# A change to a kernel

A Trainium2 kernel in Tile for eight cores. Each change is traced through the code before it is run; then its result is given, and at the end why.

## The inputs

From the reference program:

~~~python
kernel_name = 'mk_seq_postln_d1_jaxref_r4_2a0948'
_drawn_inputs = setup_float32
def setup_float32(seed: int=0):
    np.random.seed(seed)
    _w = jnp.asarray
    def _L0_attn_setup():
        import jax, jax.numpy as jnp
        import numpy as np
        N_EMBD = 256
        N_HEAD = 16
        HEAD_DIM = N_EMBD // N_HEAD
        ROPE_BASE = 10000.0
        def _apply_rotary(x, cos, sin):
            x1, x2 = (x[..., 0::2], x[..., 1::2])
            return jnp.concatenate([x1 * cos - x2 * sin, x1 * sin + x2 * cos], axis=-1)
        key = jax.random.key(0)
        k1, k2, k3, k4 = jax.random.split(key, 4)
        B, T, C = (4, 256, N_EMBD)
        x = jax.random.normal(k1, (B, T, C), dtype=jnp.float32)
        Wqkv = jax.random.normal(k2, (C, 3 * C), dtype=jnp.float32) * (1.0 / np.sqrt(C))
        Wproj = jax.random.normal(k3, (C, C), dtype=jnp.float32) * (1.0 / np.sqrt(C))
        cascade_w = jnp.ones((N_HEAD - 1,), dtype=jnp.float32) * 0.1
        return {'x': x, 'Wqkv': Wqkv, 'Wproj': Wproj, 'cascade_w': cascade_w}
    _L0_attn_in = _L0_attn_setup()
    def _L0_ffn_setup():
        import jax, jax.numpy as jnp
        import numpy as np
        B, S, H, I, E = (2, 1024, 256, 128, 8)
        key = jax.random.key(0)
        ks = jax.random.split(key, 5)
        scale_h = 1.0 / np.sqrt(H)
        scale_i = 1.0 / np.sqrt(I)
        return {'hidden_states': jax.random.normal(ks[0], (B, S, H), dtype=jnp.float32), 'gate_w': jax.random.normal(ks[1], (E, H), dtype=jnp.float32) * scale_h, 'w_gate': jax.random.normal(ks[2], (E, I, H), dtype=jnp.float32) * scale_h, 'w_up': jax.random.normal(ks[3], (E, I, H), dtype=jnp.float32) * scale_h, 'w_down': jax.random.normal(ks[4], (E, H, I), dtype=jnp.float32) * scale_i}
    _L0_ffn_in = _L0_ffn_setup()
    _d = {'L0_attn_x': _L0_attn_in['x'], 'L0_attn_Wqkv': _L0_attn_in['Wqkv'], 'L0_attn_Wproj': _L0_attn_in['Wproj'], 'L0_attn_cascade_w': _L0_attn_in['cascade_w'], 'L0_ffn_gate_w': _L0_ffn_in['gate_w'], 'L0_ffn_w_gate': _L0_ffn_in['w_gate'], 'L0_ffn_w_up': _L0_ffn_in['w_up'], 'L0_ffn_w_down': _L0_ffn_in['w_down']}
    _x0 = _d['L0_attn_x']
    _d['L0_attn_x'] = jax.random.normal(jax.random.fold_in(jax.random.key(0), 1), (16, 1024, 256), dtype=_x0.dtype)
    del _x0
    return _d
def setup_float32(seed=0):
    import zlib
    import numpy as np
    out = dict(_drawn_inputs(seed))
    spreads = {'L0_attn_cascade_w': (0.10000000149011612, 0.2)}
    factors = {}
    for name, (base, spread) in spreads.items():
        noise = np.random.default_rng([zlib.crc32(name.encode()), seed]).standard_normal(out[name].shape)
        drawn = base * np.exp(spread * noise) if base else spread * noise
        out[name] = jnp.asarray(drawn.astype(out[name].dtype))
    for name, factor in factors.items():
        out[name] = (out[name] * factor).astype(out[name].dtype)
    return out
def setup_inputs():
    return {k: jnp.asarray(v).astype(jnp.bfloat16) for k, v in setup_float32(0).items()}
~~~

## The kernel

This version passes the check below.

~~~python
import numpy as np
import ml_dtypes
import concourse.bass as bass
import concourse.tile as tile
from concourse.kernels.custom_comms.operand import get_peer_info
from concourse.libnrt import ArmIdentity
from concourse import mybir
BF = mybir.dt.bfloat16
F32 = mybir.dt.float32
ACT = mybir.ActivationFunctionType
ALU = mybir.AluOpType
AX = mybir.AxisListType
PSUM = bass.MemoryType.PSUM
_BY_LOGICAL = {a.logical: a for a in (ArmIdentity(k, n=128) for k in range(128))}
T = 1024
H = 16
NB = 2
NT = 16
NE = 8
OFF = {0: 0, 1: 1024, 7: 1920, 2: 2048, 6: 2816, 3: 3072, 5: 3712, 4: 4096}
EW = 4608
UNITS = [
    (0, 1024, [(0, 0, 512), (0, 512, 512)]),
    (1024, 1024, [(1, 0, 512), (1, 512, 384), (7, 0, 128)]),
    (2048, 1024, [(2, 0, 512), (2, 512, 256), (6, 0, 256)]),
    (3072, 1024, [(3, 0, 512), (3, 512, 128), (5, 0, 384)]),
    (4096, 512, [(4, 0, 512)]),
]
def input_shard_spec():
    return {"L0_attn_x": (("core_a", "core_b", "hbm"), None, None)}
def _tables():
    import jax.numpy as jnp
    inv = 1.0 / 10000.0 ** (jnp.arange(0, 16, 2, dtype=jnp.float32) / 16)
    t = jnp.arange(T, dtype=jnp.float32)
    tab = np.zeros((4, 4, 4, 8, T), np.float32)
    for h in range(H):
        fr = jnp.outer(t, inv * (10000.0 ** (h / H)))
        c = np.asarray(jnp.cos(fr)).T
        s = np.asarray(jnp.sin(fr)).T
        i, g = divmod(h, 4)
        tab[i, g, 0], tab[i, g, 1], tab[i, g, 2], tab[i, g, 3] = c, s, -s, c
    return np.ascontiguousarray(tab.reshape(4, 128, T).transpose(1, 0, 2))
def _consts():
    ident = np.eye(128, dtype=np.float32)
    p = np.arange(128)
    g, r, j = p // 32, (p // 8) % 4, p % 8
    R = (
        (g[:, None] == g[None, :])
        & (j[:, None] == j[None, :])
        & (r[:, None] % 2 == r[None, :] % 2)
    ).astype(np.float32)
    gm = (g[:, None] == np.arange(4)[None, :]).astype(np.float32)
    rank = np.tile((8 - np.arange(8))[None, :], (128, 1)).astype(np.float32)
    return np.concatenate([ident, R, gm, rank], axis=1)
def kernel(tc, ins, outs):
    nc = tc.nc
    x, wqkv, wproj, cw = ins["L0_attn_x"], ins["L0_attn_Wqkv"], ins["L0_attn_Wproj"], ins["L0_attn_cascade_w"]
    gate_w, w_gate, w_up, w_down = ins["L0_ffn_gate_w"], ins["L0_ffn_w_gate"], ins["L0_ffn_w_up"], ins["L0_ffn_w_down"]
    out = outs[0]
    tab_d = nc.inline_tensor(_tables().reshape(128, 4 * T), name="ropetab")
    con_d = nc.inline_tensor(_consts(), name="consts")
    from contextlib import ExitStack
    es = ExitStack()
    cst = es.enter_context(tc.tile_pool(name="cst", bufs=1))
    x_tok = cst.tile([128, NT, 256], BF, name="x_tok")
    attn = cst.tile([128, NT, 256], BF, name="attn")
    ident = cst.tile([128, 128], BF, name="ident")
    graw = cst.tile([8, 256], BF, name="graw")
    grawf = cst.tile([8, 256], F32, name="grawf")
    sel = cst.tile([8, NE, 128], BF, name="sel")
    Rm = cst.tile([128, 128], BF, name="Rm")
    con = cst.tile([128, 128 + 128 + 4 + 8], F32, name="con")
    gmask = con[:, 256:260]
    rank = con[:, 260:268]
    wp_sb = cst.tile([128, 2, 256], BF, name="wp_sb")
    gwT = cst.tile([128, 2, NE], BF, name="gwT")
    wgT = cst.tile([128, 2, NE, 128], BF, name="wgT")
    wuT = cst.tile([128, 2, NE, 128], BF, name="wuT")
    wdT = cst.tile([128, NE, 256], BF, name="wdT")
    wb = cst.tile([128, 16], F32, name="wb")
    xT = cst.tile([128, 2, NB * T], BF, name="xT")
    nc.sync.dma_start_transpose(out=xT[:, 0, 0:T], in_=x[0, :, 0:128])
    nc.sync.dma_start_transpose(out=xT[:, 1, 0:T], in_=x[0, :, 128:256])
    ps = ExitStack()
    ps_s = ps.enter_context(tc.tile_pool(name="ps_s", bufs=3, space=PSUM))
    ps_p = ps.enter_context(tc.tile_pool(name="ps_p", bufs=1, space=PSUM))
    ps_g = ps.enter_context(tc.tile_pool(name="ps_g", bufs=1, space=PSUM))
    sa = es.enter_context(tc.tile_pool(name="sa", bufs=2))
    x1 = [cst.tile([128, 4, 256], F32, name=f"x1_{c}") for c in range(4)]
    xsT = [cst.tile([128, 2, 512], BF, name=f"xsT{c}") for c in range(4)]
    nmT = [cst.tile([8, 512], BF, name=f"nmT{c}") for c in range(4)]
    def S32(shape):
        n = int(np.prod(shape))
        t_ = ps_s.tile([128, T], F32, name="S")[:, 0:n]
        return t_ if len(shape) == 1 else t_.rearrange("p (a c) -> p a c", a=shape[0])
    def S16():
        return ps_s.tile([128, 8, 128], BF, name="S")[:]
    def norm_coeffs(mv, k):
        vt = sa.tile([128, 8], F32, name="vt")[:, 0:k]
        it = sa.tile([128, 8], mybir.dt.int32, name="it")[:, 0:k]
        r = sa.tile([128, 8], F32, name="r")[:, 0:k]
        t_ = sa.tile([128, 8], F32, name="t_")[:, 0:k]
        nm = sa.tile([128, 8], F32, name="nm")[:, 0:k]
        nc.vector.tensor_scalar(vt, mv[:, 0:k, 1], 1e-5, None, ALU.add)
        nc.vector.tensor_scalar(it, vt.bitcast(mybir.dt.int32), 1, None, ALU.logical_shift_right)
        nc.vector.tensor_scalar(it, it, -1, 0x5F3759DF, ALU.mult, ALU.add)
        y0 = it.bitcast(F32)
        for _ in range(3):
            nc.vector.tensor_tensor(t_, y0, y0, ALU.mult)
            nc.vector.scalar_tensor_tensor(t_, t_, -0.5, vt, ALU.mult, ALU.mult)
            nc.vector.scalar_tensor_tensor(r, t_, 1.5, y0, ALU.add, ALU.mult)
            y0 = r
        nc.vector.scalar_tensor_tensor(nm, mv[:, 0:k, 0], -1.0, r, ALU.mult, ALU.mult)
        return r, nm
    def stage_a(c):
        y = x1[c][:]
        st6 = sa.tile([128, 4, 6], F32, name="st6")
        mv = sa.tile([128, 4, 2], F32, name="mv")
        pa = S16()
        for m in range(4):
            for kc in range(2):
                nc.tensor.transpose(pa[:, kc * 4 + m, :], attn[:, c * 4 + m, kc * 128 : (kc + 1) * 128], ident[:])
        aT = sa.tile([128, 8, 128], BF, name="aT")
        nc.scalar.copy(aT[:], pa)
        yield
        pb = S32([4, 256])
        for m in range(4):
            for kc in range(2):
                nc.tensor.matmul(pb[:, m, :], aT[:, kc * 4 + m, :], wp_sb[:, kc, :], start=kc == 0, stop=kc == 1)
        nc.vector.tensor_tensor(y, pb, x_tok[:, c * 4 : c * 4 + 4, :], ALU.add)
        for m in range(4):
            nc.vector.bn_stats(st6[:, m, :], y[:, m, :])
            nc.vector.bn_aggr(mv[:, m, :], st6[:, m, :])
        r, nm = norm_coeffs(mv, 4)
        hl = sa.tile([128, 2, 4, 256], BF, name="hl")
        for m in range(4):
            nc.scalar.activation(y[:, m, :], y[:, m, :], ACT.Identity, bias=nm[:, m : m + 1], scale=r[:, m : m + 1])
            nc.gpsimd.tensor_copy(hl[:, 0, m, :], y[:, m, :])
            nc.vector.tensor_tensor(hl[:, 1, m, :], y[:, m, :], hl[:, 0, m, :], ALU.subtract)
        yield
        xf = sa.tile([128, 2, 8, 128], BF, name="xf")
        for d in range(2):
            pc = S16()
            for m in range(4):
                for kc in range(2):
                    nc.tensor.transpose(pc[:, kc * 4 + m, :], hl[:, d, m, kc * 128 : (kc + 1) * 128], ident[:])
            if d:
                nc.vector.tensor_copy(xf[:, d, :, :], pc)
            else:
                nc.scalar.copy(xf[:, d, :, :], pc)
        yield
        pd = ps_g.tile([128, 512], F32, name="gps")
        for m in range(4):
            for n, (d, kc) in enumerate(((0, 0), (0, 1), (1, 0), (1, 1))):
                nc.tensor.matmul(
                    pd[:, m * 8 : m * 8 + 8], xf[:, d, kc * 4 + m, :], gwT[:, kc, :], start=n == 0, stop=n == 3
                )
        lg = pd[:, 0:32].rearrange("p (n e) -> p n e", n=4)
        mx = sa.tile([128, 4], F32, name="mx")
        m1 = sa.tile([128, 4, NE], F32, name="m1")
        m2 = sa.tile([128, 4], F32, name="m2")
        rw = sa.tile([128, 4], F32, name="rw")
        nm_ = sa.tile([128, 4, NE], BF, name="nm_")
        nc.vector.tensor_reduce(mx[:], lg, AX.X, ALU.max)
        nc.scalar.activation(rw[:], mx[:], ACT.Tanh, scale=0.5)
        nc.vector.tensor_tensor(m1[:], lg, mx[:].unsqueeze(2).broadcast_to([128, 4, NE]), ALU.is_equal)
        nc.vector.tensor_scalar(rw[:], rw[:], 0.5, 0.5, ALU.mult, ALU.add)
        xs = sa.tile([128, 4, 256], BF, name="xs")
        for m in range(4):
            eng = nc.gpsimd if m % 2 else nc.vector
            eng.tensor_scalar(xs[:, m, :], y[:, m, :], rw[:, m : m + 1], 1.0, ALU.mult, ALU.mult)
        nc.vector.tensor_tensor(m1[:], m1[:], rank.unsqueeze(1).broadcast_to([128, 4, NE]), ALU.mult)
        nc.vector.tensor_reduce(m2[:], m1[:], AX.X, ALU.max)
        nc.vector.tensor_tensor(nm_[:], m1[:], m2[:].unsqueeze(2).broadcast_to([128, 4, NE]), ALU.not_equal)
        yield
        pa2 = S16()
        for m in range(4):
            for kc in range(2):
                nc.tensor.transpose(pa2[:, kc * 4 + m, :], xs[:, m, kc * 128 : (kc + 1) * 128], ident[:])
        nc.scalar.copy(xsT[c][:].rearrange("p k (m c) -> p (k m) c", m=4), pa2)
        pk = ps_g.tile([128, 1024], BF, name="gps")
        for m in range(4):
            nc.tensor.transpose(pk[0:8, m * 128 : (m + 1) * 128], nm_[:, m, :], ident[:])
        nc.vector.tensor_copy(nmT[c][:], pk[0:8, 0:512])
        yield
    def step(*gens):
        for g in gens:
            next(g, None)
    ga = [stage_a(c) for c in range(4)]
    with ExitStack() as at:
        ap = at.enter_context(tc.tile_pool(name="ap", bufs=1))
        ep = at.enter_context(tc.tile_pool(name="ep", bufs=4))
        e2p = at.enter_context(tc.tile_pool(name="e2p", bufs=3))
        wk = at.enter_context(tc.tile_pool(name="wk", bufs=3))
        qkp = at.enter_context(tc.tile_pool(name="qkp", bufs=4))
        tbp = at.enter_context(tc.tile_pool(name="tbp", bufs=2))
        kpp = at.enter_context(tc.tile_pool(name="kpp", bufs=1))
        kp = at.enter_context(tc.tile_pool(name="kp", bufs=3))
        wq_sb = ap.tile([128, 2, 768], BF, name="wq_sb")
        warr = ap.tile([128, 2, 2, 4, 128], BF, name="warr")
        qkt = {}
        def alloc(kind, i, b):
            key = (kind, i, b)
            if key not in qkt:
                qkt[key] = qkp.tile([128, T], BF, name=kind)
            return qkt[key]
        tabs = {}
        def load_tab(i, eng):
            tabs[i] = tbp.tile([128, T], F32, name="tab")
            eng.dma_start(out=tabs[i][:], in_=tab_d[:, i * T : (i + 1) * T])
        v_sb = ap.tile([128, H, NT, 17], BF, name="v_sb")
        expb = [ap.tile([128, 8], F32, name=f"expb{b}") for b in range(NB)]
        wtmp = ap.tile([128, 16], BF, name="wtmp")
        for qk in (1, 0):
            for kc in range(2):
                nc.scalar.dma_start(
                    out=wq_sb[:, kc, qk * 256 : (qk + 1) * 256],
                    in_=wqkv[kc * 128 : (kc + 1) * 128, qk * 256 : (qk + 1) * 256],
                )
        nc.gpsimd.dma_start(out=con[:], in_=con_d[:, :])
        load_tab(0, nc.scalar)
        nc.scalar.dma_start(
            out=wq_sb[:, :, 512:768], in_=wqkv[:, 512:768].rearrange("(k p) c -> p k c", p=128)
        )
        nc.sync.dma_start_transpose(out=xT[:, 0, T : 2 * T], in_=x[1, :, 0:128])
        nc.sync.dma_start_transpose(out=xT[:, 1, T : 2 * T], in_=x[1, :, 128:256])
        load_tab(1, nc.gpsimd)
        nc.gpsimd.dma_start(out=wtmp[:, 0:15], in_=cw[:].unsqueeze(0).broadcast_to([128, 15]))
        nc.gpsimd.dma_start(out=wp_sb[:], in_=wproj[:, :].rearrange("(k p) c -> p k c", p=128))
        nc.gpsimd.dma_start(out=graw[:], in_=gate_w[:, :])
        for b in range(NB):
            nc.gpsimd.dma_start(out=x_tok[:, b * 8 : b * 8 + 8, :], in_=x[b].rearrange("(n p) c -> p n c", p=128))
        for kc in range(2):
            for wsrc, wdst in ((w_gate, wgT), (w_up, wuT)):
                nc.sync.dma_start_transpose(
                    out=wdst[:, kc, :, :].rearrange("p e i -> p (e i)"),
                    in_=wsrc[:, :, kc * 128 : (kc + 1) * 128].rearrange("e i c -> (e i) c"),
                )
        nc.sync.dma_start_transpose(
            out=wdT[:].rearrange("p e c -> p (e c)"), in_=w_down[:, :, :].rearrange("e c i -> (e c) i")
        )
        nc.vector.tensor_copy(Rm[:], con[:, 128:256])
        nc.vector.tensor_copy(ident[:], con[:, 0:128])
        nc.gpsimd.memset(v_sb[:, :, :, 16:17], 1.0)
        nc.gpsimd.memset(sel[:], 0.0)
        nc.gpsimd.affine_select(
            out=sel[:], in_=sel[:], pattern=[[-1, NE], [0, 128]], compare_op=ALU.not_equal, fill=-1e30, base=0, channel_multiplier=1
        )
        nc.vector.tensor_scalar(wb[:, 0:15], wtmp[:, 0:15], 1.0 / T, None, ALU.mult)
        nc.vector.tensor_copy(grawf[:], graw[:])
        for kc in range(2):
            pz = ps_g.tile([128, 512], F32, name="gps")
            nc.tensor.transpose(pz[:, 0:8], grawf[:, kc * 128 : (kc + 1) * 128], con[0:8, 0:8])
            nc.vector.tensor_copy(gwT[:, kc, :], pz[:, 0:8])
        for qk in (1, 0):
            for kc in range(2):
                for d in range(2):
                    src = wq_sb[:, kc, qk * 256 : (qk + 1) * 256].rearrange("p (h j r) -> p h r j", j=8, r=2)
                    dst = warr[:, qk, kc, :, :].rearrange("p i (g r d j) -> p (i g) r d j", g=4, r=2, d=2)[:, :, :, d, :]
                    eng = nc.gpsimd if d else nc.vector
                    eng.tensor_copy(dst, src)
        def qk_mm(qk, i, b):
            ps = ps_s.tile([128, T], F32, name="S")
            for half in range(2):
                for kc in range(2):
                    nc.tensor.matmul(
                        ps[:, half * 512 : (half + 1) * 512],
                        warr[:, qk, kc, i, :],
                        xT[:, kc, b * T + half * 512 : b * T + (half + 1) * 512],
                        start=kc == 0,
                        stop=kc == 1,
                    )
            return ps
        def projq(i, b):
            ps = qk_mm(0, i, b)
            nc.vector.tensor_tensor(alloc("qP", i, b)[:], ps[:], tabs[i][:], ALU.mult)
        kprods = {}
        def projk1(i, b):
            ps = qk_mm(1, i, b)
            kprod = kpp.tile([128, T], BF, name="kprod")
            nc.vector.tensor_tensor(kprod[:], ps[:], tabs[i][:], ALU.mult)
            kprods[(i, b)] = kprod
        def projk2(i, b):
            kprod = kprods.pop((i, b))
            ps2 = ps_s.tile([128, T], F32, name="S")
            for half in range(2):
                sl = slice(half * 512, (half + 1) * 512)
                nc.tensor.matmul(ps2[:, sl], Rm[:], kprod[:, sl], start=True, stop=True)
            nc.vector.tensor_copy(alloc("kR", i, b)[:], ps2[:])
        def vproj(b, q):
            ps = ps_s.tile([128, T], F32, name="S")
            for m in range(4):
                n = b * 8 + q * 4 + m
                for kc in range(2):
                    nc.tensor.matmul(
                        ps[:, m * 256 : (m + 1) * 256],
                        xT[:, kc, n * 128 : (n + 1) * 128],
                        wq_sb[:, kc, 512:768],
                        start=kc == 0,
                        stop=kc == 1,
                    )
            n0 = b * 8 + q * 4
            nc.vector.tensor_copy(
                v_sb[:, :, n0 : n0 + 4, 0:16],
                ps[:].rearrange("p (m h d) -> p h m d", m=4, h=16),
            )
        def kmask(h, b):
            i, g = divmod(h, 4)
            km = kp.tile([128, T], BF, name="km")
            nc.gpsimd.tensor_scalar(km[:], alloc("kR", i, b)[:], gmask[:, g : g + 1], 1.0, ALU.mult, ALU.mult)
            return km
        def unit(h, b, km, E, u):
            i = h // 4
            off, w, parts = UNITS[u]
            ps = ps_s.tile([128, T], F32, name="S")
            c = 0
            for j, t0, n in parts:
                q0 = 128 * j + t0
                nc.tensor.matmul(
                    ps[:, c : c + n], km[:, j * 128 : (j + 1) * 128], qkt[("qP", i, b)][:, q0 : q0 + n], start=True, stop=True
                )
                c += n
            nc.scalar.activation(E[:, off : off + w], ps[:, 0:w], ACT.Exp, scale=0.25)
        def diag(E):
            d0 = E[:, 0:4224].rearrange("p (a b) -> p a b", b=128)[:, 0:33:8, :]
            d1 = E[:, 1920 : 1920 + 1920].rearrange("p (a b) -> p a b", b=128)[:, 0:15:7, :]
            for dd, na in ((d0, 5), (d1, 3)):
                nc.gpsimd.affine_select(
                    out=dd, in_=dd, pattern=[[0, na], [1, 128]], compare_op=ALU.is_ge, fill=0.0, base=0, channel_multiplier=-1
                )
        def trans(E):
            E2 = e2p.tile([128, EW // 128, 128], BF, name="E2")
            nc.sync.dma_start_transpose(out=E2[:], in_=E[:])
            return E2
        def chain_pv(h, b, E):
            if h == 0:
                vp = v_sb[:, h, b * 8 : (b + 1) * 8, :]
            else:
                vpt = wk.tile([128, 8, 17], BF, name="vpt")
                nc.vector.tensor_tensor(
                    vpt[:], v_sb[:, h, b * 8 : (b + 1) * 8, :], expb[b][:].unsqueeze(2).broadcast_to([128, 8, 17]), ALU.mult
                )
                vp = vpt[:]
            pv = ps_p.tile([128, 512], F32, name="pv")
            pvv = pv[:, 0:136].rearrange("p (a d) -> p a d", d=17)
            for tb in range(8):
                for j in range(tb + 1):
                    o = OFF[j] + (tb - j) * 128
                    nc.tensor.matmul(pvv[:, tb, :], E[:, o : o + 128], vp[:, j, :], start=j == 0, stop=j == tb)
            r32 = wk.tile([128, 8], F32, name="r32")
            nc.vector.reciprocal(r32[:], pvv[:, :, 16])
            rb = None
            if h < H - 1:
                rb = wk.tile([128, 8], BF, name="rb")
                nc.vector.tensor_copy(rb[:], r32[:])
            nc.vector.tensor_tensor(
                attn[:, b * 8 : (b + 1) * 8, h * 16 : (h + 1) * 16],
                pvv[:, :, 0:16],
                r32[:].unsqueeze(2).broadcast_to([128, 8, 16]),
                ALU.mult,
            )
            return rb
        def chain_g(h, b, E2, rb):
            gps = ps_g.tile([128, 512], F32, name="gps")
            for j in range(8):
                for tb in range(j, 8):
                    nc.tensor.matmul(
                        gps[:, j : j + 1], E2[:, OFF[j] // 128 + tb - j, :], rb[:, tb : tb + 1], start=tb == j, stop=tb == 7
                    )
            if h == 0:
                return gps[:, 0:8]
            gt = wk.tile([128, 8], F32, name="gt")
            nc.vector.tensor_tensor(gt[:], gps[:, 0:8], expb[b][:], ALU.mult)
            return gt[:]
        def chain_x(h, b, src):
            nc.scalar.activation(expb[b][:], src, ACT.Exp, scale=wb[:, h : h + 1])
        for b in range(NB):
            projk1(0, b)
            projq(0, b)
            projk2(0, b)
            vproj(b, 0)
            vproj(b, 1)
        LEAD = 3
        order = [(h, 0) for h in range(LEAD)]
        for h in range(H - LEAD):
            order += [(h, 1), (h + LEAD, 0)]
        order += [(h, 1) for h in range(H - LEAD, H)]
        NK = len(order)
        pos = {it: k for k, it in enumerate(order)}
        LOOK = 3
        fillers = {}
        for i in range(1, 4):
            for b in range(NB):
                k0 = pos[(4 * i, b)]
                for n, f in enumerate((projk1, projk2, projq)):
                    fillers.setdefault(k0 - 6 + 2 * n, []).append(
                        lambda f=f, i=i, b=b: f(i, b)
                    )
        chains = {}
        for k, (h, b) in enumerate(order):
            kc = k + (LOOK if h < H - 1 else 2)
            kc = max(kc, pos[(h - 1, b)] + LOOK + 1) if h == H - 1 else kc
            chains.setdefault(kc, []).append((h, b))
        a_from = max(k for k, v in chains.items() if (H - 1, 0) in v)
        st = {}
        kms = {0: kmask(*order[0])}
        for k in range(max(chains) + 1):
            As = chains.get(k, [])
            if k < NK:
                h, b = order[k]
                if k in (1, 12):
                    load_tab(2 if k == 1 else 3, nc.gpsimd)
                km = kms.pop(k)
                E = ep.tile([128, EW], BF, name="E")
                unit(h, b, km, E, 0)
            rbs = [chain_pv(A[0], A[1], st[A][0]) for A in As]
            if k < NK:
                unit(h, b, km, E, 1)
                unit(h, b, km, E, 2)
                for f in fillers.get(k, []):
                    f()
                if k + 1 < NK:
                    kms[k + 1] = kmask(*order[k + 1])
                unit(h, b, km, E, 3)
            srcs = [chain_g(A[0], A[1], st[A][1], rb) if A[0] < H - 1 else None for A, rb in zip(As, rbs)]
            if k < NK:
                unit(h, b, km, E, 4)
            for A, src in zip(As, srcs):
                if src is not None:
                    chain_x(A[0], A[1], src)
            if k < NK:
                diag(E)
                st[(h, b)] = (E, trans(E) if h < H - 1 else None)
            if k > a_from:
                step(ga[0], ga[1])
    groups = [list(range(8))]
    with ExitStack() as t1:
        tp = t1.enter_context(tc.tile_pool(name="tp", bufs=1))
        wt = t1.enter_context(tc.tile_pool(name="wt", bufs=2))
        every = tp.tile([128, 7, NT, 256], BF, name="every")
        outt = [tp.tile([128, 4, 256], BF, name=f"outt{c}") for c in range(4)]
        def moe(c):
            hh = wt.tile([128, NE, 512], BF, name="hh")
            for e in range(NE):
                gu = S32([2, 512])
                nc.tensor.matmul(gu[:, 0, :], sel[:, e, :], nmT[c][:], start=True, stop=False)
                for kc in range(2):
                    nc.tensor.matmul(gu[:, 0, :], wgT[:, kc, e, :], xsT[c][:, kc, :], start=False, stop=kc == 1)
                for kc in range(2):
                    nc.tensor.matmul(gu[:, 1, :], wuT[:, kc, e, :], xsT[c][:, kc, :], start=kc == 0, stop=kc == 1)
                sg = wt.tile([128, 512], BF, name="sg")
                nc.scalar.activation(sg[:], gu[:, 0, :], ACT.Silu)
                nc.vector.tensor_tensor(hh[:, e, :], gu[:, 1, :], sg[:], ALU.mult)
                yield
            pd = S32([4, 256])
            z = wt.tile([128, 4, 256], F32, name="z")
            st6 = wt.tile([128, 4, 6], F32, name="st6b")
            mv = wt.tile([128, 4, 2], F32, name="mvb")
            for m in range(4):
                for e in range(NE):
                    nc.tensor.matmul(
                        pd[:, m, :], hh[:, e, m * 128 : (m + 1) * 128], wdT[:, e, :], start=e == 0, stop=e == NE - 1
                    )
            for m in range(4):
                nc.vector.tensor_tensor(z[:, m, :], pd[:, m, :], x1[c][:, m, :], ALU.add)
                nc.vector.bn_stats(st6[:, m, :], z[:, m, :])
                nc.vector.bn_aggr(mv[:, m, :], st6[:, m, :])
            r, nm = norm_coeffs(mv, 4)
            for m in range(4):
                nc.scalar.activation(outt[c][:, m, :], z[:, m, :], ACT.Identity, bias=nm[:, m : m + 1], scale=r[:, m : m + 1])
            yield
        ENG = mybir.EngineType
        with tc.collective(
            replica_groups=groups, shared_outs=[every[:]], sems=4, alternate_barrier_sems=True
        ) as cc:
            def send(c):
                for arm in tc.SwitchCoreId([ENG.Pool, ENG.SP], n=128):
                    rk = arm.logical % 8
                    base = arm.logical - rk
                    if rk:
                        p = get_peer_info(arm.pa, _BY_LOGICAL[base].pa)
                        cc.remote_dma(
                            every[:, rk - 1, c * 4 : c * 4 + 4, :].rearrange("p n c -> p (n c)"),
                            outt[c][:].rearrange("p n c -> p (n c)"),
                            remote_sem=cc.sems[c],
                            pid=p.peer_pid,
                            routing_id=p.peer_routing_id,
                            dma_engine_mask=p.peer_dma_mask,
                        )
                    else:
                        if c == 0:
                            cc.wait_entry_barrier(synchronizes=[every[:]])
                        inc = sum(
                            bin(get_peer_info(_BY_LOGICAL[base + q].pa, arm.pa).peer_dma_mask).count("1")
                            for q in range(1, 8)
                        )
                        cc.wait_inc(cc.sems[c], inc, acquire=[every[:, :, c * 4 : c * 4 + 4, :]])
                        for q in range(8):
                            src = outt[c][:] if q == 0 else every[:, q - 1, c * 4 : c * 4 + 4, :]
                            nc.sync.dma_start(
                                out=out[2 * q + c // 2, (c % 2) * 512 : (c % 2) * 512 + 512, :].rearrange(
                                    "(n p) c -> p n c", p=128
                                ),
                                in_=src,
                            )
            while next(ga[0], 1) is None:
                step(ga[1])
            m0 = moe(0)
            for _ in range(5):
                step(m0, ga[2], ga[3])
                step(m0)
            send(0)
            for c in range(1, 4):
                for _ in moe(c):
                    pass
                send(c)
    ps.close()
    es.close()
~~~

## The check

Each version is built for the chip and then run in the instruction-level simulator with its race detector on. The run must end, and the outputs must be finite and agree with the reference within bounds. A version can fail by a data race, a semaphore race, a deadlock, NaN or inf, wrong values, a read of memory that it has not written, or a refusal by the build. The simulator fills memory that was never written with NaN and refuses most reads of bytes that still belong to an earlier tile. Tile gives a tile its slot at its first write; tiles of one tag take their slots in the order in which the code first writes them, while other ready work may be reordered; a deadlock over slots is found when the kernel is built. The race detector takes semaphore waits and drains, with what follows from them, as order. Queue order serves between TensorE's matmuls and transposes, except in the row-tile case below; on another engine it does not order a compute instruction's write after an earlier compute instruction's read, whatever the distance. It also counts as data races, when nothing orders them, two engines on one PSUM bank and 32-partition quadrant, reads included; two matmuls from different row tiles of one tiling mode into one bank and quadrant; and two Pool instructions in which different Q7 cores both read or both write the same 16 partitions, the cores being counted from each operand's start partition. A wait on an engine's compute instruction covers its earlier compute instructions. Most reads of SBUF or PSUM bytes last written under another tensor's name are refused, padding included.

## Change 1, to the kernel above

~~~diff
--- before.py
+++ after.py
@@ -105,7 +105,7 @@
         nc.vector.tensor_scalar(it, vt.bitcast(mybir.dt.int32), 1, None, ALU.logical_shift_right)
         nc.vector.tensor_scalar(it, it, -1, 0x5F3759DF, ALU.mult, ALU.add)
         y0 = it.bitcast(F32)
-        for _ in range(3):
+        for _ in range(2):
             nc.vector.tensor_tensor(t_, y0, y0, ALU.mult)
             nc.vector.scalar_tensor_tensor(t_, t_, -0.5, vt, ALU.mult, ALU.mult)
             nc.vector.scalar_tensor_tensor(r, t_, 1.5, y0, ALU.add, ALU.mult)
@@ -165,7 +165,7 @@
         nc.scalar.activation(rw[:], mx[:], ACT.Tanh, scale=0.5)
         nc.vector.tensor_tensor(m1[:], lg, mx[:].unsqueeze(2).broadcast_to([128, 4, NE]), ALU.is_equal)
         nc.vector.tensor_scalar(rw[:], rw[:], 0.5, 0.5, ALU.mult, ALU.add)
-        xs = sa.tile([128, 4, 256], BF, name="xs")
+        xs = sa.tile([128, 4, 256], BF, name="xs", bufs=1)
         for m in range(4):
             eng = nc.gpsimd if m % 2 else nc.vector
             eng.tensor_scalar(xs[:, m, :], y[:, m, :], rw[:, m : m + 1], 1.0, ALU.mult, ALU.mult)
@@ -194,7 +194,7 @@
         wk = at.enter_context(tc.tile_pool(name="wk", bufs=3))
         qkp = at.enter_context(tc.tile_pool(name="qkp", bufs=4))
         tbp = at.enter_context(tc.tile_pool(name="tbp", bufs=2))
-        kpp = at.enter_context(tc.tile_pool(name="kpp", bufs=1))
+        kpp = at.enter_context(tc.tile_pool(name="kpp", bufs=2))
         kp = at.enter_context(tc.tile_pool(name="kp", bufs=3))
         wq_sb = ap.tile([128, 2, 768], BF, name="wq_sb")
         warr = ap.tile([128, 2, 2, 4, 128], BF, name="warr")
@@ -211,54 +211,53 @@
         v_sb = ap.tile([128, H, NT, 17], BF, name="v_sb")
         expb = [ap.tile([128, 8], F32, name=f"expb{b}") for b in range(NB)]
         wtmp = ap.tile([128, 16], BF, name="wtmp")
-        for qk in (1, 0):
-            for kc in range(2):
-                nc.scalar.dma_start(
-                    out=wq_sb[:, kc, qk * 256 : (qk + 1) * 256],
-                    in_=wqkv[kc * 128 : (kc + 1) * 128, qk * 256 : (qk + 1) * 256],
-                )
         nc.gpsimd.dma_start(out=con[:], in_=con_d[:, :])
+        for kc in range(2):
+            nc.scalar.dma_start(out=wq_sb[:, kc, 256:512], in_=wqkv[kc * 128 : (kc + 1) * 128, 256:512])
         load_tab(0, nc.scalar)
+        nc.scalar.dma_start(out=wq_sb[:, :, 0:256], in_=wqkv[:, 0:256].rearrange("(k p) c -> p k c", p=128))
+        nc.sync.dma_start_transpose(out=xT[:, 0, T : 2 * T], in_=x[1, :, 0:128])
+        nc.sync.dma_start_transpose(out=xT[:, 1, T : 2 * T], in_=x[1, :, 128:256])
         nc.scalar.dma_start(
             out=wq_sb[:, :, 512:768], in_=wqkv[:, 512:768].rearrange("(k p) c -> p k c", p=128)
         )
-        nc.sync.dma_start_transpose(out=xT[:, 0, T : 2 * T], in_=x[1, :, 0:128])
-        nc.sync.dma_start_transpose(out=xT[:, 1, T : 2 * T], in_=x[1, :, 128:256])
-        load_tab(1, nc.gpsimd)
-        nc.gpsimd.dma_start(out=wtmp[:, 0:15], in_=cw[:].unsqueeze(0).broadcast_to([128, 15]))
-        nc.gpsimd.dma_start(out=wp_sb[:], in_=wproj[:, :].rearrange("(k p) c -> p k c", p=128))
-        nc.gpsimd.dma_start(out=graw[:], in_=gate_w[:, :])
-        for b in range(NB):
-            nc.gpsimd.dma_start(out=x_tok[:, b * 8 : b * 8 + 8, :], in_=x[b].rearrange("(n p) c -> p n c", p=128))
-        for kc in range(2):
-            for wsrc, wdst in ((w_gate, wgT), (w_up, wuT)):
-                nc.sync.dma_start_transpose(
-                    out=wdst[:, kc, :, :].rearrange("p e i -> p (e i)"),
-                    in_=wsrc[:, :, kc * 128 : (kc + 1) * 128].rearrange("e i c -> (e i) c"),
-                )
-        nc.sync.dma_start_transpose(
-            out=wdT[:].rearrange("p e c -> p (e c)"), in_=w_down[:, :, :].rearrange("e c i -> (e c) i")
-        )
-        nc.vector.tensor_copy(Rm[:], con[:, 128:256])
-        nc.vector.tensor_copy(ident[:], con[:, 0:128])
-        nc.gpsimd.memset(v_sb[:, :, :, 16:17], 1.0)
-        nc.gpsimd.memset(sel[:], 0.0)
-        nc.gpsimd.affine_select(
-            out=sel[:], in_=sel[:], pattern=[[-1, NE], [0, 128]], compare_op=ALU.not_equal, fill=-1e30, base=0, channel_multiplier=1
-        )
-        nc.vector.tensor_scalar(wb[:, 0:15], wtmp[:, 0:15], 1.0 / T, None, ALU.mult)
-        nc.vector.tensor_copy(grawf[:], graw[:])
-        for kc in range(2):
-            pz = ps_g.tile([128, 512], F32, name="gps")
-            nc.tensor.transpose(pz[:, 0:8], grawf[:, kc * 128 : (kc + 1) * 128], con[0:8, 0:8])
-            nc.vector.tensor_copy(gwT[:, kc, :], pz[:, 0:8])
         for qk in (1, 0):
             for kc in range(2):
                 for d in range(2):
                     src = wq_sb[:, kc, qk * 256 : (qk + 1) * 256].rearrange("p (h j r) -> p h r j", j=8, r=2)
                     dst = warr[:, qk, kc, :, :].rearrange("p i (g r d j) -> p (i g) r d j", g=4, r=2, d=2)[:, :, :, d, :]
-                    eng = nc.gpsimd if d else nc.vector
-                    eng.tensor_copy(dst, src)
+                    nc.vector.tensor_copy(dst, src)
+            if qk:
+                nc.vector.tensor_copy(Rm[:], con[:, 128:256])
+        def late_setup():
+            nc.gpsimd.memset(v_sb[:, :, :, 16:17], 1.0)
+            nc.vector.tensor_copy(ident[:], con[:, 0:128])
+            load_tab(1, nc.gpsimd)
+            nc.gpsimd.dma_start(out=wtmp[:, 0:15], in_=cw[:].unsqueeze(0).broadcast_to([128, 15]))
+            nc.vector.tensor_scalar(wb[:, 0:15], wtmp[:, 0:15], 1.0 / T, None, ALU.mult)
+        def later_setup():
+            nc.gpsimd.dma_start(out=wp_sb[:], in_=wproj[:, :].rearrange("(k p) c -> p k c", p=128))
+            nc.gpsimd.dma_start(out=graw[:], in_=gate_w[:, :])
+            for b in range(NB):
+                nc.gpsimd.dma_start(out=x_tok[:, b * 8 : b * 8 + 8, :], in_=x[b].rearrange("(n p) c -> p n c", p=128))
+            for kc in range(2):
+                for wsrc, wdst in ((w_gate, wgT), (w_up, wuT)):
+                    nc.sync.dma_start_transpose(
+                        out=wdst[:, kc, :, :].rearrange("p e i -> p (e i)"),
+                        in_=wsrc[:, :, kc * 128 : (kc + 1) * 128].rearrange("e i c -> (e i) c"),
+                    )
+            nc.sync.dma_start_transpose(
+                out=wdT[:].rearrange("p e c -> p (e c)"), in_=w_down[:, :, :].rearrange("e c i -> (e c) i")
+            )
+            nc.gpsimd.memset(sel[:], 0.0)
+            nc.gpsimd.affine_select(
+                out=sel[:], in_=sel[:], pattern=[[-1, NE], [0, 128]], compare_op=ALU.not_equal, fill=-1e30, base=0, channel_multiplier=1
+            )
+            nc.vector.tensor_copy(grawf[:], graw[:])
+            for kc in range(2):
+                pz = ps_g.tile([128, 512], F32, name="gps")
+                nc.tensor.transpose(pz[:, 0:8], grawf[:, kc * 128 : (kc + 1) * 128], con[0:8, 0:8])
+                nc.vector.tensor_copy(gwT[:, kc, :], pz[:, 0:8])
         def qk_mm(qk, i, b):
             ps = ps_s.tile([128, T], F32, name="S")
             for half in range(2):
@@ -374,12 +373,24 @@
             return gt[:]
         def chain_x(h, b, src):
             nc.scalar.activation(expb[b][:], src, ACT.Exp, scale=wb[:, h : h + 1])
-        for b in range(NB):
-            projk1(0, b)
-            projq(0, b)
-            projk2(0, b)
-            vproj(b, 0)
-            vproj(b, 1)
+        def first_proj(qk, half):
+            sl = slice(half * 512, (half + 1) * 512)
+            ps = ps_s.tile([128, T], F32, name="S")[:, 0:512]
+            for kc in range(2):
+                nc.tensor.matmul(ps, warr[:, qk, kc, 0, :], xT[:, kc, sl], start=kc == 0, stop=kc == 1)
+            if qk == 0:
+                nc.vector.tensor_tensor(alloc("qP", 0, 0)[:, sl], ps, tabs[0][:, sl], ALU.mult)
+                return
+            if half == 0:
+                kprods[(0, 0)] = kpp.tile([128, T], BF, name="kprod")
+            nc.vector.tensor_tensor(kprods[(0, 0)][:, sl], ps, tabs[0][:, sl], ALU.mult)
+            ps2 = ps_s.tile([128, T], F32, name="S")[:, 0:512]
+            nc.tensor.matmul(ps2, Rm[:], kprods[(0, 0)][:, sl], start=True, stop=True)
+            nc.scalar.copy(alloc("kR", 0, 0)[:, sl], ps2)
+        first_proj(1, 0)
+        first_proj(1, 1)
+        first_proj(0, 0)
+        first_proj(0, 1)
         LEAD = 3
         order = [(h, 0) for h in range(LEAD)]
         for h in range(H - LEAD):
@@ -393,9 +404,21 @@
             for b in range(NB):
                 k0 = pos[(4 * i, b)]
                 for n, f in enumerate((projk1, projk2, projq)):
-                    fillers.setdefault(k0 - 6 + 2 * n, []).append(
+                    fillers.setdefault((k0 - 6 + 2 * n) if (i, b) != (1, 0) else (3, 4, 5)[n], []).append(
                         lambda f=f, i=i, b=b: f(i, b)
                     )
+        for k0, f in (
+            (0, late_setup),
+            (0, lambda: vproj(0, 0)),
+            (0, lambda: vproj(0, 1)),
+            (1, lambda: projk1(0, 1)),
+            (1, lambda: projk2(0, 1)),
+            (1, lambda: projq(0, 1)),
+            (2, later_setup),
+            (2, lambda: vproj(1, 0)),
+            (3, lambda: vproj(1, 1)),
+        ):
+            fillers.setdefault(k0, []).append(f)
         chains = {}
         for k, (h, b) in enumerate(order):
             kc = k + (LOOK if h < H - 1 else 2)
@@ -408,8 +431,8 @@
             As = chains.get(k, [])
             if k < NK:
                 h, b = order[k]
-                if k in (1, 12):
-                    load_tab(2 if k == 1 else 3, nc.gpsimd)
+                if k in (4, 12):
+                    load_tab(2 if k == 4 else 3, nc.gpsimd)
                 km = kms.pop(k)
                 E = ep.tile([128, EW], BF, name="E")
                 unit(h, b, km, E, 0)
@@ -439,7 +462,7 @@
         wt = t1.enter_context(tc.tile_pool(name="wt", bufs=2))
         every = tp.tile([128, 7, NT, 256], BF, name="every")
         outt = [tp.tile([128, 4, 256], BF, name=f"outt{c}") for c in range(4)]
-        def moe(c):
+        def moe(c, parts=((0, 4),)):
             hh = wt.tile([128, NE, 512], BF, name="hh")
             for e in range(NE):
                 gu = S32([2, 512])
@@ -453,52 +476,57 @@
                 nc.vector.tensor_tensor(hh[:, e, :], gu[:, 1, :], sg[:], ALU.mult)
                 yield
             pd = S32([4, 256])
-            z = wt.tile([128, 4, 256], F32, name="z")
-            st6 = wt.tile([128, 4, 6], F32, name="st6b")
-            mv = wt.tile([128, 4, 2], F32, name="mvb")
             for m in range(4):
                 for e in range(NE):
                     nc.tensor.matmul(
                         pd[:, m, :], hh[:, e, m * 128 : (m + 1) * 128], wdT[:, e, :], start=e == 0, stop=e == NE - 1
                     )
-            for m in range(4):
-                nc.vector.tensor_tensor(z[:, m, :], pd[:, m, :], x1[c][:, m, :], ALU.add)
-                nc.vector.bn_stats(st6[:, m, :], z[:, m, :])
-                nc.vector.bn_aggr(mv[:, m, :], st6[:, m, :])
-            r, nm = norm_coeffs(mv, 4)
-            for m in range(4):
-                nc.scalar.activation(outt[c][:, m, :], z[:, m, :], ACT.Identity, bias=nm[:, m : m + 1], scale=r[:, m : m + 1])
+            for m0, m1_ in parts:
+                k = m1_ - m0
+                z = wt.tile([128, 4, 256], F32, name="z")[:, 0:k, :]
+                st6 = wt.tile([128, 4, 6], F32, name="st6b")
+                mv = wt.tile([128, 4, 2], F32, name="mvb")
+                nc.vector.tensor_tensor(z, pd[:, m0:m1_, :], x1[c][:, m0:m1_, :], ALU.add)
+                for m in range(k):
+                    nc.vector.bn_stats(st6[:, m, :], z[:, m, :])
+                    nc.vector.bn_aggr(mv[:, m, :], st6[:, m, :])
+                r, nm = norm_coeffs(mv, k)
+                for m in range(k):
+                    nc.scalar.activation(
+                        outt[c][:, m0 + m, :], z[:, m, :], ACT.Identity, bias=nm[:, m : m + 1], scale=r[:, m : m + 1]
+                    )
             yield
         ENG = mybir.EngineType
         with tc.collective(
-            replica_groups=groups, shared_outs=[every[:]], sems=4, alternate_barrier_sems=True
+            replica_groups=groups, shared_outs=[every[:]], sems=5, alternate_barrier_sems=True
         ) as cc:
-            def send(c):
+            def send(c, si, m0=0, m1_=4):
                 for arm in tc.SwitchCoreId([ENG.Pool, ENG.SP], n=128):
                     rk = arm.logical % 8
                     base = arm.logical - rk
                     if rk:
                         p = get_peer_info(arm.pa, _BY_LOGICAL[base].pa)
                         cc.remote_dma(
-                            every[:, rk - 1, c * 4 : c * 4 + 4, :].rearrange("p n c -> p (n c)"),
-                            outt[c][:].rearrange("p n c -> p (n c)"),
-                            remote_sem=cc.sems[c],
+                            every[:, rk - 1, c * 4 + m0 : c * 4 + m1_, :].rearrange("p n c -> p (n c)"),
+                            outt[c][:, m0:m1_, :].rearrange("p n c -> p (n c)"),
+                            remote_sem=cc.sems[si],
                             pid=p.peer_pid,
                             routing_id=p.peer_routing_id,
                             dma_engine_mask=p.peer_dma_mask,
                         )
                     else:
-                        if c == 0:
+                        if si == 0:
                             cc.wait_entry_barrier(synchronizes=[every[:]])
                         inc = sum(
                             bin(get_peer_info(_BY_LOGICAL[base + q].pa, arm.pa).peer_dma_mask).count("1")
                             for q in range(1, 8)
                         )
-                        cc.wait_inc(cc.sems[c], inc, acquire=[every[:, :, c * 4 : c * 4 + 4, :]])
+                        cc.wait_inc(cc.sems[si], inc, acquire=[every[:, :, c * 4 + m0 : c * 4 + m1_, :]])
                         for q in range(8):
-                            src = outt[c][:] if q == 0 else every[:, q - 1, c * 4 : c * 4 + 4, :]
+                            src = outt[c][:, m0:m1_, :] if q == 0 else every[:, q - 1, c * 4 + m0 : c * 4 + m1_, :]
+                            t0 = (c % 2) * 512
                             nc.sync.dma_start(
-                                out=out[2 * q + c // 2, (c % 2) * 512 : (c % 2) * 512 + 512, :].rearrange(
+                                out=out[2 * q + c // 2, t0 + m0 * 128 : t0 + m1_ * 128, :].rearrange(
                                     "(n p) c -> p n c", p=128
                                 ),
                                 in_=src,
@@ -509,10 +537,14 @@
             for _ in range(5):
                 step(m0, ga[2], ga[3])
                 step(m0)
-            send(0)
-            for c in range(1, 4):
+            send(0, 0)
+            for c in range(1, 3):
                 for _ in moe(c):
                     pass
-                send(c)
+                send(c, c)
+            for _ in moe(3, ((0, 2), (2, 4))):
+                pass
+            send(3, 3, 0, 2)
+            send(3, 4, 2, 4)
     ps.close()
     es.close()
~~~

### Trace

1. Hunks in order.
 - `norm_coeffs`: Newton rounds go from 3 to 2.
 - `xs`: tag in pool `sa` goes from 2 slots to 1.
 - `kpp`: `kprod` goes from 1 slot to 2.
 - Setup: loads are reordered, and all `warr` copies move to VectorE. Much of the rest moves into `late_setup` (v_sb ones, ident, tab 1, wtmp, wb) and `later_setup` (wp_sb, graw, x_tok, MoE weights, sel, gwT).
 - The b loop of projections becomes `first_proj` on halves plus fillers at k = 0..3; the (1,0) fillers move to 3, 4, 5.
 - `load_tab(2)` moves from k=1 to k=4.
 - `moe` takes `parts`.
 - `sems=5`; `send(c, si, m0, m1_)`; chunk 3 is sent in two halves.

2. Newton. The shift-and-subtract seed of 1/sqrt is off by at most about 3.4%. The error maps to about 1.5e²: 1.7e-3 after one round, about 5e-6 after two. That is far below one bf16 step. The argmax of the router sees each token's logits scaled by one common factor, because `nm` and the activation use the same `r`. This does not move a winner beyond rounding.

3. `xs` with one slot: can the second writer wait for a reader that can never run? In `step(ga[0], ga[1])` both generators write `xs` in their fourth step, while ga[0] reads its own in the fifth. So ga[1]'s first write, on VectorE for m=0, needs ga[0]'s eight `pa2` transposes, which come later in code.
 The positions come first. (h,1) sits at 3+2h and (h+3,0) at 4+2h for h ≤ 12, so (15,0) is at 28 and (13..15,1) at 29..31. Chain (15,0) has kc = max(30, 26+4) = 30, so `a_from` = 30. Chain (15,1) has kc = max(33, 30+4) = 34. Steps run at k = 31..34, four of them, so both generators stop after their `xs` writes. Then `while next(ga[0], 1) is None` runs ga[0]'s fifth step.

4. What does ga[0]'s fifth step need? It needs its own `xs`, `ident`, and an `S` slot. No `S` tile is first written between ga[1]'s fourth step and `pa2`, and earlier `S` tiles (`pc`, `pb`) are read by copies or adds that do not touch ga[1]'s `xs`. `pk` needs the single `gps` slot, which ga[1]'s `pd` holds. Its readers are `tensor_reduce` and the `is_equal`, both independent of `xs`. ga[0]'s `nm_` is already complete.
 So the transposes are ready work and can be scheduled while ga[1]'s write is held back. Release follows, and no cycle exists. Between the two steps stand the pool closing and the `tc.collective` entry. The printed lines do not show an instruction there that depends on `xs`; its inner scheduling is not printed.

5. Same question for ga[2] and ga[3]. In round 4 both write `xs`; then come `step(m0)` (e=7) and, in round 5, the ninth m0 step (`pd`, norm), then ga[2]'s transposes. The `S` order is gu(7), pd, pa2. gu(7) is read by Silu and the `hh` multiply, and pd by the `z` add; none needs ga[3]'s `xs`. The m0 norm takes third tiles of the two-slot tags `vt`, `r`, `nm`. The older holder, ga[2], finished with them in its second step. Five rounds exhaust ga[2] and ga[3], and every `xs` reader precedes `send(0, 0)` in code. Closed by the absence of any edge from these to ga[3]'s `xs`.

6. SBUF space. `xs` is 4·256·2 = 2048 bytes and loses a slot. `kprod` is 1024·2 = 2048 bytes and gains one. The net is zero during attention, and there is less afterwards. PSUM stays at 6+1+1 banks.

7. `first_proj`. `kprods` and `alloc` are defined above the calls. `first_proj(1,0)` creates `kprod` and fills columns 0..511; `first_proj(1,1)` fills 512..1023. Each `ps` and `ps2` is one 512-column fp32 bank. The multiply reads one PSUM operand and `tabs[0]` in SBUF. `nc.scalar.copy` reads PSUM and writes bf16 to SBUF, which is legal. Both `kR` halves exist before `kms = {0: kmask(...)}`, and both `qP` halves before `unit` at k=0. `Rm` is copied after the qk=1 arrangement, before its first matmul.

8. Setup sources. K, Q and V columns of `wq_sb` are 256:512, 0:256 and 512:768, all loaded before the `warr` copies and `vproj`. `con` is loaded first. `src` and `dst` are [128,16,2,8] for both d, fine on VectorE. `xT` batch 1 is loaded before the k=1 fillers.

9. Moved reads, trip by trip.
 - k=0: `late_setup`, then vproj(0,·).
 - k=1: kR(0,1) and qP(0,1), in the order projk1, projk2, projq.
 - k=2: `later_setup` and vproj(1,0), then `kmask(0,1)` for k=3, whose kR exists.
 - k=3: `chain_pv(0,0)` runs before the fillers. It reads v_sb for b=0 including the ones column, written at k=0. `chain_x(0,0)` reads `wb`, written at k=0.
 - (0,1)'s chain is at k=6; vproj(1,1) was at k=3.
 - kR(1,0) comes at k=4 and qP(1,0) at k=5. `kmask(4,0)` runs at k=5 after the fillers, and its unit at k=6.
 - k=11, (4,1): pos 11 gives fillers 5, 7, 9.
 At k=5, projq(1,0) precedes projk1(1,1). `ident`, `x_tok`, `wp_sb`, `gwT` and `sel` are first read from k=31 on. No read precedes its writer.

10. Tables. `load_tab(1)` at k=0 takes the second slot; its first reader is projk1(1,0) at k=3. `load_tab(2)` at k=4 reuses tab 0, whose last reader is projq(0,1) at k=1; its first reader is projk1(2,0) at k=8. `load_tab(3)` at k=12 reuses tab 1, last read by projq(1,1) at k=9; its first reader is projk1(3,0) at 16. For `qP`, the fifth tile (2,0) at k=12 reuses (0,0), last read by unit (3,0) at k=4.

11. `pz` in `later_setup` takes the `gps` slot twice at k=2, before the first `chain_g` at k=3, and each is read by its copy. The weight transposes stay on SP beside `trans(E)`. The Trainium skill's DMA page warns about transposes from two descriptor streams; these are all on SP, one stream.

12. `moe` parts. For (0,4), `z` covers 4·256 fp32 and reads `pd` over two banks in one add, one PSUM operand, as `stage_a` reads `pb`. For chunk 3, parts (0,2) and (2,4) give k=2. `mv[:, 0:2, 1]` is written for m=0,1 before use, and outputs go to m0+m = 0..3. Every row of `outt[3]` is written before either send.

13. Sends. si runs 0, 1, 2, 3, 4, each used once, under `sems=5`. `wait_entry_barrier` fires once, at si=0. For chunk 3 halves, `every[:, rk-1, 12:14]` and `[14:16]` match `acquire` slices and the local sources. Output rows are 512+0..255 and 512+256..511. Each `inc` counts one remote DMA per peer on its own semaphore, so no wait can be met by another chunk's increments.

14. Weighing. The riskiest new access is ga[1]'s write into the single `xs` slot ahead, in code, of ga[0]'s transposes. It closes on `pk` and `pa2` needing nothing from that write. A build deadlock remains possible only if the collective's entry blocks reordering. A smaller risk is the fifth semaphore. No certain fault was found, so a pass is forecast.

Verdict before the run: it passes the check (chance of passing: 83 in 100).

### Result

The version passed the check.

## Why change 1 passed

A near version deadlocked:

~~~text
concourse.bass_interp.DeadlockException: Deadlock detected!
Tile tab_506 (needed by I-507, InstDMACopy from kernel.py::210) is waiting for a slot of tag 'tab' (without tag= or offset=, a tile's tag is its name) of pool 'tbp' (bufs=2); all of that tag's slots are held by tab_171, tab_230.
Tile kprod_295 (needed by I-296, InstTensorTensor from kernel.py::280) is waiting for a slot of tag 'kprod' (without tag= or offset=, a tile's tag is its name) of pool 'kpp' (bufs=1); all of that tag's slots are held by kprod_288.
If the tiles on a line above must be live at the same time, raise bufs= for their tag or give some of them another tag.
[cut]
~~~

From that version to this one:

~~~diff
--- before.py
+++ after.py
@@ -166,5 +166,5 @@
         nc.vector.tensor_tensor(m1[:], lg, mx[:].unsqueeze(2).broadcast_to([128, 4, NE]), ALU.is_equal)
         nc.vector.tensor_scalar(rw[:], rw[:], 0.5, 0.5, ALU.mult, ALU.add)
-        xs = sa.tile([128, 4, 256], BF, name="xs")
+        xs = sa.tile([128, 4, 256], BF, name="xs", bufs=1)
         for m in range(4):
             eng = nc.gpsimd if m % 2 else nc.vector
@@ -195,5 +195,5 @@
         qkp = at.enter_context(tc.tile_pool(name="qkp", bufs=4))
         tbp = at.enter_context(tc.tile_pool(name="tbp", bufs=2))
-        kpp = at.enter_context(tc.tile_pool(name="kpp", bufs=1))
+        kpp = at.enter_context(tc.tile_pool(name="kpp", bufs=2))
         kp = at.enter_context(tc.tile_pool(name="kp", bufs=3))
         wq_sb = ap.tile([128, 2, 768], BF, name="wq_sb")
@@ -405,5 +405,5 @@
                 k0 = pos[(4 * i, b)]
                 for n, f in enumerate((projk1, projk2, projq)):
-                    fillers.setdefault(k0 - 6 + 2 * n + (b == 0 and i == 1), []).append(
+                    fillers.setdefault((k0 - 6 + 2 * n) if (i, b) != (1, 0) else (3, 4, 5)[n], []).append(
                         lambda f=f, i=i, b=b: f(i, b)
                     )
~~~

The tight place is the one-at-a-time handling of `kprod` beside the in-order first writes of tag `S`. In the near version `k0 - 6 + 2 * n + (b == 0 and i == 1)` with `pos[(4, 0)]` = 6 puts `projk1`, `projk2`, `projq` of (1, 0) at k = 1, 3, 5. That entry precedes the appended `projk1(0, 1)` in the k = 1 list.

So `kprod_288`, likely (1, 0), held the only slot of `kpp` while `kprod_295`, likely (0, 1), waited in I-296. The seven ids from 288 to 294 fit that tile, its multiply, one `S` tile and four matmuls.

The holder is freed by `projk2(1, 0)` at k = 3, whose `ps2` is an `S` tile. The earlier `ps2` of `projk2(0, 1)` must be written first and reads `kprod_295`. The stated rule that tiles of one tag are first written in code order closes the cycle. `tab_506` likely waits downstream, since `projq(0, 1)` still needs table 0.

Here `(3, 4, 5)[n]` puts (1, 0) after (0, 1), so every `projk1` meets its `projk2` before the next `projk1`: 1–1, 3–4, 5–7, 8–10, 13–15, 16–18, 21–23. `bufs=2` is a second remedy; by the same trace either alone likely breaks this cycle (not run).

On a chip. No chip run of this version is shown, and a pass in the simulator leaves that open.

The trace in hindsight. The forecast was right, but partly for another reason. The trace named the `xs` slot as the riskiest place. Step 6 treated `kprod` only as bytes, and no step followed its slot or the `S` order among the fillers; steps 4 and 5 looked at `S` only around `pa2`. So the "only if" of step 14, about a remaining build deadlock, was not earned by the trace. Step 9 did lay out the deciding trips (k=1, and 3, 4, 5) with correct numbers, but tested only readers against writers.

Step 5, "takes third tiles of the two-slot tags": `norm_coeffs` runs for ga[0] to ga[3] first, so m0 takes the fifth; the slot it needs is still ga[2]'s, as written.

Step 4 rested on unprinted scheduling at the collective's entry. The pass settles that the single `xs` slot builds, and that the fifth semaphore and the half sends were accepted.

To carry over. When a filler schedule is moved and a tile lives from one filler to a later one, list the lifetimes in code order per tag and check that no freeing step waits behind a blocked first write of another tag, as `kprod` behind `S` here.
